# Rework of the attention side-work queue: block transposes held back around block moves, plus the opening products of the hidden layer reordered

A Trainium2 kernel in Tile, reviewed for correctness before it was run.

## The reference

~~~python
import numpy as np
import jax
import jax.numpy as jnp
def _softmax(x, axis=-1):
    return jax.nn.softmax(x, axis=axis)
def _gelu(x):
    return jax.nn.gelu(x, approximate=True)
def _silu(x):
    return jax.nn.silu(x)
def _sigmoid(x):
    return jax.nn.sigmoid(x)
def _layernorm(x, axis=-1, eps=1e-05):
    m = jnp.mean(x, axis=axis, keepdims=True)
    v = jnp.var(x, axis=axis, keepdims=True)
    return (x - m) / jnp.sqrt(v + eps)
def _scatter_add(tgt, idx, src, axis=0):
    return tgt.at[idx].add(src)
def _segment_sum(src, seg, n):
    return jax.ops.segment_sum(src, seg, n)
kernel_name = 'mk_decoder_postln_d1_seqx_r2_06634d'
def setup_inputs(seed: int=0):
    np.random.seed(seed)
    _w = jnp.asarray
    def _rec_inputs():
        import jax
        import jax.numpy as jnp
        _rk = jax.random.key(seed)
        x = 2.818e-05 + 1 * jax.random.normal(jax.random.fold_in(_rk, 1), (8, 512, 512), jnp.float32)
        _lenS = 512 - jax.random.randint(jax.random.fold_in(_rk, 7), (8,), 0, max(1, 512 // 4) + 1, jnp.int32)
        _lenS2 = 512 - jax.random.randint(jax.random.fold_in(_rk, 8), (8,), 0, max(1, 512 // 4) + 1, jnp.int32)
        _ctx_2048P = jax.random.normal(jax.random.fold_in(_rk, 11), (8, 16, 1024), jnp.float32)
        _ctx_2048c = jax.random.dirichlet(jax.random.fold_in(_rk, 511), 0.3 * jnp.ones((16,), jnp.float32), (8, 512))
        _ctx_2048t = jnp.einsum('bsk,bkd->bsd', _ctx_2048c, _ctx_2048P)
        _ctx_2048t = _ctx_2048t * jax.lax.rsqrt(jnp.mean(jnp.square(_ctx_2048t)) + 1e-12) * 0.953939
        ctx_2048 = -0.000125008 + 0.999885 * (_ctx_2048t + 0.3 * jax.random.normal(jax.random.fold_in(_rk, 611), (8, 512, 1024), jnp.float32))
        _validS = jnp.arange(512)[None, :] < _lenS[:, None]
        _validS2 = jnp.arange(512)[None, :] < _lenS2[:, None]
        _causal = jnp.tril(jnp.ones((512, 512), dtype=bool))
        mask_BxS2_fk1 = jnp.where(jnp.broadcast_to(_validS2[:, :], (8, 512)), 1.0, 0.0).astype(jnp.float32)
        return (x, ctx_2048, mask_BxS2_fk1)
    x, ctx_2048, mask_BxS2_fk1 = _rec_inputs()
    def _L0_attn_setup():
        import jax, jax.numpy as jnp
        import numpy as np
        T, B, E, H = (512, 2, 512, 16)
        D = E // H
        R = 2 * T - 1
        def _rel_shift(x):
            b, h, q, r = x.shape
            zp = jnp.zeros((b, h, q, 1), x.dtype)
            xp = jnp.concatenate([zp, x], axis=3)
            xp = xp.reshape(b, h, r + 1, q)[:, :, 1:, :]
            return xp.reshape(b, h, q, r)
        key = jax.random.key(seed)
        ks = jax.random.split(key, 8)
        std = (2.0 / (E + E)) ** 0.5
        return {'x': jax.random.normal(ks[0], (T, B, E), jnp.float32), 'pos': jax.random.normal(ks[1], (R, 1, E), jnp.float32), 'in_proj_weight': jax.random.normal(ks[2], (3 * E, E), jnp.float32) * std, 'in_proj_bias': jnp.zeros((3 * E,), jnp.float32), 'pos_proj_weight': jax.random.normal(ks[3], (E, E), jnp.float32) * std, 'pos_proj_bias': jnp.zeros((E,), jnp.float32), 'out_proj_weight': jax.random.normal(ks[4], (E, E), jnp.float32) * std, 'out_proj_bias': jnp.zeros((E,), jnp.float32), 'r_w_bias': jax.random.normal(ks[5], (H, D), jnp.float32) * 0.02, 'r_r_bias': jax.random.normal(ks[6], (H, D), jnp.float32) * 0.02}
    _L0_attn_all = _L0_attn_setup()
    _L0_attn_in = {k: v for k, v in _L0_attn_all.items() if k in ('pos', 'in_proj_weight', 'in_proj_bias', 'pos_proj_weight', 'pos_proj_bias', 'out_proj_weight', 'out_proj_bias', 'r_w_bias', 'r_r_bias')}
    del _L0_attn_all
    def _L0_xattn_setup():
        import jax, jax.numpy as jnp
        import numpy as np
        B, S, T = (32, 256, 256)
        SRC_SIZE, TGT_SIZE, OUT_SIZE, NUM_HEAD = (1024, 512, 512, 8)
        HEAD_DIM = OUT_SIZE // NUM_HEAD
        key = jax.random.key(seed)
        ks = jax.random.split(key, 12)
        src = jax.random.normal(ks[0], (B, S, SRC_SIZE), dtype=jnp.float32)
        tgt = jax.random.normal(ks[1], (B, T, TGT_SIZE), dtype=jnp.float32)
        src_mask = (jax.random.uniform(ks[2], (B, S)) > 0.3).astype(jnp.float32)
        src_mask = src_mask.at[:, 0].set(1.0)
        tgt_mask = (jax.random.uniform(ks[3], (B, T)) > 0.3).astype(jnp.float32)
        tgt_mask = tgt_mask.at[:, 0].set(1.0)
        def lin(k, out_f, in_f):
            return jax.random.normal(k, (out_f, in_f), dtype=jnp.float32) / np.sqrt(in_f)
        W_src = lin(ks[4], 2 * OUT_SIZE, SRC_SIZE)
        b_src = jnp.zeros((2 * OUT_SIZE,), jnp.float32)
        W_tgt = lin(ks[5], OUT_SIZE, TGT_SIZE)
        b_tgt = jnp.zeros((OUT_SIZE,), jnp.float32)
        W_out = lin(ks[6], OUT_SIZE, OUT_SIZE + TGT_SIZE)
        b_out = jnp.zeros((OUT_SIZE,), jnp.float32)
        return {'src': src, 'tgt': tgt, 'src_mask': src_mask, 'tgt_mask': tgt_mask, 'W_src': W_src, 'b_src': b_src, 'W_tgt': W_tgt, 'b_tgt': b_tgt, 'W_out': W_out, 'b_out': b_out}
    _L0_xattn_all = _L0_xattn_setup()
    _L0_xattn_in = {k: v for k, v in _L0_xattn_all.items() if k in ('W_src', 'b_src', 'W_tgt', 'b_tgt', 'W_out', 'b_out')}
    del _L0_xattn_all
    def _L0_ffn_setup():
        import jax, jax.numpy as jnp
        import numpy as np
        EXP_W, MAN_W = (4, 3)
        EXP_MAC, MAN_MAC = (5, 10)
        B, S, D = (8, 1024, 512)
        H = 4 * D
        def float_quantize(x, exp, man):
            bias = 2 ** (exp - 1) - 1
            min_exp = 1 - bias
            max_val = (2.0 - 2.0 ** (-man)) * 2.0 ** bias
            ax = jnp.abs(x)
            e = jnp.floor(jnp.log2(jnp.where(ax > 0, ax, 1.0)))
            e = jnp.maximum(e, float(min_exp))
            scale = jnp.exp2(e - man)
            q = jnp.round(x / scale) * scale
            q = jnp.where(jnp.abs(q) > max_val, jnp.sign(x) * jnp.inf, q)
            return jnp.where(ax == 0, x, q)
        key = jax.random.key(seed)
        k = jax.random.split(key, 5)
        return {'x': jax.random.normal(k[0], (B, S, D), dtype=jnp.float32), 'w1': jax.random.normal(k[1], (H, D), dtype=jnp.float32) * 0.02, 'b1': jax.random.normal(k[2], (H,), dtype=jnp.float32) * 0.02, 'w2': jax.random.normal(k[3], (D, H), dtype=jnp.float32) * 0.02, 'b2': jax.random.normal(k[4], (D,), dtype=jnp.float32) * 0.02}
    _L0_ffn_all = _L0_ffn_setup()
    _L0_ffn_in = {k: v for k, v in _L0_ffn_all.items() if k in ('w1', 'b1', 'w2', 'b2')}
    del _L0_ffn_all
    return {'x': x, 'ctx_2048': ctx_2048, 'mask_BxS2_fk1': mask_BxS2_fk1, 'L0_attn_pos': _L0_attn_in['pos'], 'L0_attn_in_proj_weight': _L0_attn_in['in_proj_weight'], 'L0_attn_in_proj_bias': _L0_attn_in['in_proj_bias'], 'L0_attn_pos_proj_weight': _L0_attn_in['pos_proj_weight'], 'L0_attn_pos_proj_bias': _L0_attn_in['pos_proj_bias'], 'L0_attn_out_proj_weight': _L0_attn_in['out_proj_weight'], 'L0_attn_out_proj_bias': _L0_attn_in['out_proj_bias'], 'L0_attn_r_w_bias': _L0_attn_in['r_w_bias'], 'L0_attn_r_r_bias': _L0_attn_in['r_r_bias'], 'L0_xattn_W_src': _L0_xattn_in['W_src'], 'L0_xattn_b_src': _L0_xattn_in['b_src'], 'L0_xattn_W_tgt': _L0_xattn_in['W_tgt'], 'L0_xattn_b_tgt': _L0_xattn_in['b_tgt'], 'L0_xattn_W_out': _L0_xattn_in['W_out'], 'L0_xattn_b_out': _L0_xattn_in['b_out'], 'L0_ffn_w1': _L0_ffn_in['w1'], 'L0_ffn_b1': _L0_ffn_in['b1'], 'L0_ffn_w2': _L0_ffn_in['w2'], 'L0_ffn_b2': _L0_ffn_in['b2']}
def reference(x, ctx_2048, mask_BxS2_fk1, L0_attn_pos, L0_attn_in_proj_weight, L0_attn_in_proj_bias, L0_attn_pos_proj_weight, L0_attn_pos_proj_bias, L0_attn_out_proj_weight, L0_attn_out_proj_bias, L0_attn_r_w_bias, L0_attn_r_r_bias, L0_xattn_W_src, L0_xattn_b_src, L0_xattn_W_tgt, L0_xattn_b_tgt, L0_xattn_W_out, L0_xattn_b_out, L0_ffn_w1, L0_ffn_b1, L0_ffn_w2, L0_ffn_b2):
    import jax
    import jax.numpy as jnp
    def _L0_attn_ref(x, pos, in_proj_weight, in_proj_bias, pos_proj_weight, pos_proj_bias, out_proj_weight, out_proj_bias, r_w_bias, r_r_bias):
        import jax, jax.numpy as jnp
        import numpy as np
        T, B, E, H = (512, 2, 512, 16)
        D = E // H
        R = 2 * T - 1
        def _rel_shift(x):
            b, h, q, r = x.shape
            zp = jnp.zeros((b, h, q, 1), x.dtype)
            xp = jnp.concatenate([zp, x], axis=3)
            xp = xp.reshape(b, h, r + 1, q)[:, :, 1:, :]
            return xp.reshape(b, h, q, r)
        t, b, e = x.shape
        h, d = r_w_bias.shape
        qkv = x @ in_proj_weight.T + in_proj_bias
        q, k, v = jnp.split(qkv, 3, axis=-1)
        q = q.reshape(t, b, h, d)
        k = k.reshape(t, b, h, d)
        v = v.reshape(t, b, h, d)
        p = (pos @ pos_proj_weight.T + pos_proj_bias).reshape(-1, h, d)
        scale = 1.0 / jnp.sqrt(jnp.asarray(d, x.dtype))
        ac = jnp.einsum('tbhd,sbhd->bhts', q + r_w_bias, k)
        bd = jnp.einsum('tbhd,rhd->bhtr', q + r_r_bias, p)
        bd = _rel_shift(bd)[..., :t]
        attn = jax.nn.softmax((ac + bd) * scale, axis=-1)
        ctx = jnp.einsum('bhts,sbhd->tbhd', attn, v).reshape(t, b, e)
        return ctx @ out_proj_weight.T + out_proj_bias
    def _L0_xattn_ref(src, tgt, src_mask, tgt_mask, W_src, b_src, W_tgt, b_tgt, W_out, b_out):
        import jax, jax.numpy as jnp
        import numpy as np
        B, S, T = (32, 256, 256)
        SRC_SIZE, TGT_SIZE, OUT_SIZE, NUM_HEAD = (1024, 512, 512, 8)
        HEAD_DIM = OUT_SIZE // NUM_HEAD
        b, s, _ = src.shape
        t = tgt.shape[1]
        src_trans = jnp.einsum('bsf,of->bso', src, W_src) + b_src
        tgt_trans = jnp.einsum('btf,of->bto', tgt, W_tgt) + b_tgt
        src_trans = src_trans * src_mask[:, :, None]
        tgt_trans = tgt_trans * tgt_mask[:, :, None]
        src_key, src_val = jnp.split(src_trans, 2, axis=2)
        k = src_key.reshape(b, s, NUM_HEAD, HEAD_DIM)
        v = src_val.reshape(b, s, NUM_HEAD, HEAD_DIM)
        q = tgt_trans.reshape(b, t, NUM_HEAD, HEAD_DIM)
        scores = jnp.einsum('bthd,bshd->bhts', q, k) / np.sqrt(HEAD_DIM)
        scores = jnp.where(src_mask[:, None, None, :] == 0, -jnp.inf, scores)
        attn = jax.nn.softmax(scores, axis=-1)
        tgt_update = jnp.einsum('bhts,bshd->bthd', attn, v).reshape(b, t, OUT_SIZE)
        cat_tgt = jnp.concatenate([tgt, tgt_update], axis=2)
        return jnp.einsum('btf,of->bto', cat_tgt, W_out) + b_out
    def _L0_ffn_ref(x, w1, b1, w2, b2):
        import jax, jax.numpy as jnp
        import numpy as np
        EXP_W, MAN_W = (4, 3)
        EXP_MAC, MAN_MAC = (5, 10)
        B, S, D = (8, 1024, 512)
        H = 4 * D
        def float_quantize(x, exp, man):
            bias = 2 ** (exp - 1) - 1
            min_exp = 1 - bias
            max_val = (2.0 - 2.0 ** (-man)) * 2.0 ** bias
            ax = jnp.abs(x)
            e = jnp.floor(jnp.log2(jnp.where(ax > 0, ax, 1.0)))
            e = jnp.maximum(e, float(min_exp))
            scale = jnp.exp2(e - man)
            q = jnp.round(x / scale) * scale
            q = jnp.where(jnp.abs(q) > max_val, jnp.sign(x) * jnp.inf, q)
            return jnp.where(ax == 0, x, q)
        h = jax.nn.relu(jnp.einsum('bsd,hd->bsh', x, w1) + b1)
        hq = float_quantize(h, EXP_W, MAN_W)
        wq = float_quantize(w2, EXP_W, MAN_W)
        bq = float_quantize(b2, EXP_MAC, MAN_MAC)
        out = jnp.einsum('bsh,dh->bsd', hq, wq) + bq
        out = float_quantize(out, EXP_MAC, MAN_MAC)
        return out
    x = _layernorm(x + _L0_attn_ref(x, L0_attn_pos, L0_attn_in_proj_weight, L0_attn_in_proj_bias, L0_attn_pos_proj_weight, L0_attn_pos_proj_bias, L0_attn_out_proj_weight, L0_attn_out_proj_bias, L0_attn_r_w_bias, L0_attn_r_r_bias), axis=-1)
    x = _layernorm(x + _L0_xattn_ref(ctx_2048, x, mask_BxS2_fk1, mask_BxS2_fk1, L0_xattn_W_src, L0_xattn_b_src, L0_xattn_W_tgt, L0_xattn_b_tgt, L0_xattn_W_out, L0_xattn_b_out), axis=-1)
    x = _layernorm(x + _L0_ffn_ref(x, L0_ffn_w1, L0_ffn_b1, L0_ffn_w2, L0_ffn_b2), axis=-1)
    return x
_drawn_inputs = setup_inputs
def setup_inputs(seed=0):
    import zlib
    import numpy as np
    out = dict(_drawn_inputs(seed))
    spreads = {'L0_attn_in_proj_bias': (0.0, 0.1),
     'L0_attn_pos_proj_bias': (0.0, 0.8),
     'L0_attn_out_proj_bias': (0.0, 0.1),
     'L0_xattn_b_src': (0.0, 0.1),
     'L0_xattn_b_tgt': (0.0, 0.689),
     'L0_xattn_b_out': (0.0, 0.1)}
    factors = {'L0_attn_r_w_bias': 7.683,
     'L0_attn_r_r_bias': 7.813,
     'L0_ffn_b1': 3.902,
     'L0_ffn_b2': 3.021}
    for name, (base, spread) in spreads.items():
        noise = np.random.default_rng([zlib.crc32(name.encode()), seed]).standard_normal(out[name].shape)
        drawn = base * np.exp(spread * noise) if base else spread * noise
        out[name] = jnp.asarray(drawn.astype(out[name].dtype))
    for name, factor in factors.items():
        out[name] = (out[name] * factor).astype(out[name].dtype)
    return out
~~~

## The kernel before

This version passed the check below.

Parts that the change does not touch are left out, as marked.

~~~python
import math
from contextlib import ExitStack
import concourse.bass as bass
import concourse.tile as tile
from concourse import bass_utils, mybir
from concourse.masks import make_identity
from concourse._compat import with_exitstack
F32 = mybir.dt.float32
F16 = mybir.dt.float16
F8 = mybir.dt.float8e4
AF = mybir.ActivationFunctionType
ALU = mybir.AluOpType
AX = mybir.AxisListType
PSUM = bass.MemoryType.PSUM
P = 128
E = 512
EC = E // P
T, NB, H1, D1 = 8, 512, 16, 32
NJ = NB // P
S, FS, H2, D2 = 512, 1024, 8, 64
FC = FS // P
ST = S // P
HID = 2048
HC = HID // P
EPS = 1e-5
MASKED = 1e30
FMAX = 3.4e38
C_BQR, C_BPOS, C_BK, C_BT, C_BV, C_BVS, C_BKI, C_RW, C_B1 = range(0, 36, 4)
NCOLS = C_B1 + HC
# ... lines 30 to 53 left out
):
# ... lines 55 to 57 left out
    const = ctx.enter_context(tc.tile_pool(name="const", bufs=1))
    ident = const.tile([P, P], F32, name="ident")
    make_identity(nc, ident)
    eps = const.tile([P, 1], F32, name="eps")
    nc.gpsimd.memset(eps, EPS)
    colv = const.tile([P, NCOLS], F32, name="colv")
    nc.sync.dma_start(colv, cols)
    maskcol = const.tile([P, T, ST], F32, name="maskcol")
# ... lines 66 to 68 left out
    dram = ctx.enter_context(
        tc.tile_pool(name="dram", bufs=1, space=bass.MemoryType.DRAM)
    )
    x1d = [dram.tile([NJ, P, E], F32, name=f"x1d{t}") for t in range(T)]
    w1d = [dram.tile([P, 7, 2, P], F32, name=f"w1d{n}") for n in range(HC // 2)]
    kd = [dram.tile([P, EC, S], F32, name=f"kd{t}") for t in range(T)]
    vd = [dram.tile([P, ST, E], F32, name=f"vd{t}") for t in range(T)]
    def load_row(pool, r, name):
        tl = pool.tile([P, E], F32, name=name)
        nc.sync.dma_start(tl, rows[r].partition_broadcast(P))
        return tl
    def stats_of(pool, mv, src, name):
        st = pool.tile([P, 6], F32, tag="bnst", name=f"st_{name}")
        nc.vector.bn_stats(st, src)
        nc.vector.bn_aggr(mv, st)
    def rstd_of(pool, mvs, n, name):
        sd = pool.tile([P, n], F32, tag="sd", name=f"sd_{name}")
        nc.scalar.activation(sd, mvs[:, :, 1], AF.Sqrt, bias=eps)
        rs = pool.tile([P, n], F32, tag="rs", name=f"rs_{name}")
# ... lines 88 to 104 left out
    big = ctx.enter_context(tc.tile_pool(name="big", bufs=1))
    def project_context(t, w_src, ct_of, ps_pool, ps_tag, st_pool, st_tag):
        def keys(o):
            ps = ps_pool.tile([P, S], F32, tag=ps_tag, name=f"psk{t}_{o}")
# ... lines 109 to 116 left out
            st = st_pool.tile([P, S], F32, tag=st_tag, name=f"kst{t}_{o}")
            nc.scalar.activation(st, ps, AF.Identity, bias=col(C_BK + o))
            nc.scalar.dma_start(kd[t][:, o, :], st)
        def values(s):
            ps = ps_pool.tile([P, E], F32, tag=ps_tag, name=f"psv{t}_{s}")
# ... lines 122 to 129 left out
            st = st_pool.tile([P, E], F32, tag=st_tag, name=f"vst{t}_{s}")
            nc.scalar.activation(st, ps, AF.Copy, scale=maskcol[:, t, s : s + 1])
            nc.scalar.dma_start(vd[t][:, s, :], st)
        return [lambda o=o: keys(o) for o in range(EC)] + [
            lambda s=s: values(s) for s in range(ST)
        ]
    with ExitStack() as ph:
        wa = ph.enter_context(tc.tile_pool(name="wa", bufs=1))
        w_in = wa.tile([P, EC, 3 * E], F32, name="w_in")
        w_o = wa.tile([P, EC, E], F32, name="w_o")
        gp = wa.tile([P, EC, H1, 15], F32, name="gp")
        gc = wa.tile([P, H1, 15], F32, name="gc")
        bo = wa.tile([P, E], F32, name="bo")
        ps_mm = ph.enter_context(tc.tile_pool(name="a_mm", bufs=2, space=PSUM))
        ps_bd = ph.enter_context(tc.tile_pool(name="a_bd", bufs=1, space=PSUM))
        ps_tr = ph.enter_context(tc.tile_pool(name="a_tr", bufs=1, space=PSUM))
        ps_o = ph.enter_context(tc.tile_pool(name="a_o", bufs=1, space=PSUM))
        ps_kv = ph.enter_context(tc.tile_pool(name="a_kv", bufs=3, space=PSUM))
# ... lines 148 to 151 left out
        with tc.tile_pool(name="setup", bufs=1) as sp:
            w_p = sp.tile([P, EC, E], F32, name="w_p")
            nc.scalar.dma_start(w_p, chunked(w_posT))
            pos = sp.tile([P, EC, 15], F32, name="pos")
            nc.scalar.dma_start(pos, chunked(posT)[:, :, 0:15])
            rr = sp.tile([P, EC], F32, name="rr")
            nc.scalar.dma_start(rr, rrc)
            wq = sp.tile([P, EC, E], F32, name="wq")
# ... lines 160 to 162 left out
            pz = sp.tile([P, EC, 4, 15], F32, name="pz")
            pzb = sp.tile([P, EC, 4, 15], F32, name="pzb")
            zb = sp.tile([P, EC, 4, 15], F32, name="zb")
            bsum = sp.tile([P, EC], F32, name="bsum")
# ... lines 167 to 172 left out
            bwr = sp.tile([P, EC], F32, name="bwr")
# ... lines 174 to 176 left out
            bqr = sp.tile([P, EC], F32, name="bqr")
# ... lines 178 to 180 left out
            for c in range(EC):
                pp = ps_kv.tile([P, 15], F32, tag="kv", name=f"pp{c}")
# ... lines 183 to 211 left out
            one = sp.tile([P, P], F32, name="one")
            nc.gpsimd.memset(one, 1.0)
            brep = sp.tile([P, P], F32, name="brep")
            brew = sp.tile([P, P], F32, name="brew")
            for c in range(EC):
                for e in range(EC):
                    pg = ps_kv.tile([P, 4, 15], F32, tag="kv", name=f"pg{c}_{e}")
# ... lines 219 to 227 left out
                pg = ps_kv.tile([P, 4, 15], F32, tag="kv", name=f"pc{c}")
# ... lines 229 to 239 left out
            pb = ps_o.tile([P, E], F32, tag="po", name="pbo")
# ... lines 241 to 252 left out
        xtp = ph.enter_context(tc.tile_pool(name="xtp", bufs=8))
        kvp = ph.enter_context(tc.tile_pool(name="kvp", bufs=1))
        qp = ph.enter_context(tc.tile_pool(name="qp", bufs=2))
        prp = ph.enter_context(tc.tile_pool(name="prp", bufs=1))
        rp = ph.enter_context(tc.tile_pool(name="rp", bufs=5))
        sm = ph.enter_context(tc.tile_pool(name="sma", bufs=2))
        cxp = ph.enter_context(tc.tile_pool(name="cxp", bufs=10))
        tcp = ph.enter_context(tc.tile_pool(name="tcp", bufs=5))
        kst = ph.enter_context(tc.tile_pool(name="kst", bufs=4))
        HH = H1 // 2
        HW = HH * D1
        def project(xt, part, name):
            ps = ps_mm.tile([P, E], F32, tag="mm", name=f"ps_{name}")
# ... lines 266 to 274 left out
        for j in range(NJ):
            k_all = kvp.tile([P, T, E], F32, tag="k", name=f"k{j}")
            v_all = kvp.tile([P, T, E], F32, tag="v", name=f"v{j}")
            sc = kvp.tile([P, T, P], F32, tag="sc", name=f"sc{j}")
            xts = []
            for t in range(T):
                xt = xtp.tile([P, EC, P], F32, tag="xt", name=f"xt{j}_{t}")
                nc.sync.dma_start(xt, xT[t, j])
                xts.append(xt)
                ps = project(xt, 1, f"k{j}_{t}")
                nc.scalar.copy(k_all[:, t, :], ps)
            for t in range(T):
                ps = project(xts[t], 0, f"q{j}_{t}")
                qw = qp.tile([P, E], F32, tag="qw", name=f"qw{j}_{t}")
                nc.vector.tensor_tensor(qw, ps, bqw, ALU.add)
                if t % 4 == 0:
                    bd = ps_bd.tile([P, 4, H1, T], F32, tag="bd", name=f"bd{j}_{t}")
# ... lines 292 to 299 left out
                for g in range(2):
                    fs = slice(g * HW, (g + 1) * HW)
                    pr = prp.tile([P, HH, T, D1], F32, tag="pr", name=f"pq{j}_{t}_{g}")
# ... lines 303 to 329 left out
            red = sm.tile([P, T * H1], F32, tag="red", name=f"mx{j}")
# ... lines 331 to 335 left out
            den = sm.tile([P, T * H1], F32, tag="red", name=f"den{j}")
            nc.vector.tensor_reduce(den, sc3, AX.X, ALU.add)
            rden = sm.tile([P, T * H1], F32, tag="rden", name=f"rden{j}")
# ... lines 339 to 342 left out
            for t in range(T):
                ao = qp.tile([P, E], F32, tag="ao", name=f"ao{j}_{t}")
                for g in range(2):
                    fs = slice(g * HW, (g + 1) * HW)
                    pr = prp.tile([P, T, HH, D1], F32, tag="pr", name=f"pv{j}_{t}_{g}")
# ... lines 348 to 364 left out
                pt = ps_tr.tile([P, E], F32, tag="tr", name=f"aot{j}_{t}")
# ... lines 366 to 368 left out
                aoT = qp.tile([P, E], F32, tag="aoT", name=f"aoT{j}_{t}")
                nc.scalar.copy(aoT, pt)
                po = ps_o.tile([P, E], F32, tag="po", name=f"po{j}_{t}")
# ... lines 372 to 379 left out
                xin = rp.tile([P, E], F32, tag="r", name=f"r{j}_{t}")
# ... lines 381 to 383 left out
                if t % 4 == 0:
                    mvs = sm.tile([P, 4, 2], F32, tag="mv1", name=f"mva{j}_{t}")
                    rts = []
                r = xin
                rts.append(r)
                nc.vector.tensor_tensor(r, po, r, ALU.add)
                stats_of(sm, mvs[:, t % 4, :], r, f"a{j}_{t}")
# ... lines 391 to 396 left out
        td = [
            [dram.tile([P, 5, W2], F32, name=f"td{t}_{f}") for f in range(HF)]
            for t in range(T - 1)
        ]
        def halves(part):
            w = big.tile([P, 7, HF, W2], F32, tag="big", name=f"w7{part}")
# ... lines 403 to 410 left out
        def context_of(t, part):
            lo, hi, tx = [], [], []
            for f in range(HF):
                a = cxp.tile([P, S], F32, tag="ct", name=f"cl{part}{t}_{f}")
                b = cxp.tile([P, S], F32, tag="ct", name=f"ch{part}{t}_{f}")
                x = tcp.tile([P, 3, W2], F32, tag="tx", name=f"tx{part}{t}_{f}")
                nc.sync.dma_start(b, ctxT[t, (HF + f) * P : (HF + f + 1) * P, :])
                if part == 0:
# ... lines 419 to 426 left out
                    nc.sync.dma_start(td[t][f][:, 2:5], x)
                else:
                    nc.sync.dma_start(a, td[t][f][:, 0:2])
                    nc.sync.dma_start(x, td[t][f][:, 2:5])
                lo.append(a)
                hi.append(b)
                tx.append(x)
            return lo, hi, tx
        for part in range(2):
            w7 = halves(part)
            for t in range(T - 1):
# ... lines 438 to 442 left out
                for i in range(2):
                    ps = slice(i * P, (i + 1) * P)
                    def product(bank, a, b, start):
                        for f in range(HF):
                            nc.tensor.matmul(
                                bank[:, first],
                                lhsT=w7[:, a, f, ps] if part == 0 else b[f][:, ps],
                                rhs=b[f] if part == 0 else w7[:, a, f, :],
                                start=start and f == 0,
                                stop=f == HF - 1,
                                skip_group_check=not start,
                            )
                    def bank(name):
                        return ps_kv.tile(
                            [P, S], F32, tag="kv", name=f"{name}{part}{t}_{i}"
                        )
                    st = [
                        kst.tile([P, S], F32, tag="st", name=f"st{part}{t}_{i}_{k}")
# ... lines 461 to 463 left out
                    for r in range(2):
                        for c in range(2):
                            k, q = (r, c) if part == 0 else (c, r)
                            at[r, c] = k, st[k][:, (first, second)[q]]
                    def put(r, c, src):
                        k, dst = at[r, c]
                        n = i + 2 * k
                        with tc.high_priority():
                            if part == 0:
                                nc.scalar.activation(
                                    dst, src[:, first], AF.Identity, bias=col(C_BK + n)
                                )
                            else:
                                nc.scalar.activation(
                                    dst,
# ... lines 479 to 482 left out
                    def add(r, c, src):
                        k, dst = at[r, c]
                        n = i + 2 * k
                        with tc.high_priority():
                            if part == 0:
                                nc.vector.tensor_tensor(dst, src[:, first], dst, ALU.add)
                            else:
                                nc.vector.scalar_tensor_tensor(
                                    dst,
# ... lines 492 to 500 left out
                    z = bank("pz")
                    product(z, S1, t1, True)
                    put(1, 1, z)
                    x = bank("px")
                    product(x, A11, b11, True)
                    add(0, 0, x)
                    product(x, S2, t2, False)
                    put(0, 1, x)
                    product(z, S4, b22, False)
                    add(0, 1, z)
                    product(x, S3, t3, False)
                    add(1, 1, x)
                    product(x, A22, t4, False)
                    put(1, 0, x)
                    for k in range(2):
                        d = (kd, vd)[part][t]
                        nc.scalar.dma_start(d[:, i + 2 * k, :], st[k])
    with ExitStack() as ph:
        def pool(name, bufs, **kw):
            return ph.enter_context(
                tc.tile_pool(name=name, bufs=bufs, reuse_waits="tile", **kw)
            )
        wb = pool("wb", 1)
        qx = pool("qx", 1)
        mp = pool("mp", 1)
        kvd = pool("kvd", 2)
        sp = pool("sp", 7)
        pbp = pool("pb", 1)
        ptp = pool("ptp", 1)
        sm = pool("smb", 4)
        ps_b = pool("b_b", 4, space=PSUM)
        ps_s = pool("b_s", 2, space=PSUM)
        def bank(name):
            return ps_b.tile([P, S], F32, tag="b", name=name)
        urgent, side = [], []
        credit = 0.0
        def settle(tag):
            for q in (urgent, side):
                while any(item[0] == tag for item in q):
                    q.pop(0)[2]()
        moves, later = [], []
        attended = 0
        def move():
            while moves and moves[0][0] <= attended:
                moves.pop(0)[1]()
            for item in later:
                item[0] -= 1
            while later and later[0][0] < 0:
                later.pop(0)[1]()
        def run(cost, step):
            nonlocal credit
            move()
            credit += 0.7 * cost
            while credit > 0 and (urgent or side):
                _, work, f = (urgent or side).pop(0)
                credit -= work
                f()
            credit = min(credit, 0.0)
            step()
        w_tgt = wb.tile([P, EC, E], F32, name="w_tgt")
        nc.sync.dma_start(w_tgt, chunked(w_tgtT))
        w_xo = wb.tile([P, 2 * EC, E], F32, name="w_xo")
        nc.sync.dma_start(w_xo, chunked(w_xoT))
        bxo = load_row(wb, R_BXO, "bxo")
        x1Ts = wb.tile([P, 2, EC, S], F32, name="x1Ts")
        w2q = wb.tile([P, HC, E], F8, name="w2q")
        b2q = wb.tile([P, E], F16, name="b2q")
        half = [slice(h * D2, (h + 1) * D2) for h in range(2)]
        x1, x1T, qT, uT, mb, mvb, kT, v, pb, pT, x2T, hq, mvc = ({} for _ in range(13))
        def load(t):
            mbc = mp.tile([P, S], F32, tag="mbc", name=f"mbc{t}")
            nc.sync.dma_start(mbc, mask[t].partition_broadcast(P))
            mq = mp.tile([P, S], F32, tag="mq", name=f"mq{t}")
            nc.gpsimd.tensor_scalar(mq, mbc, -1.0 / math.sqrt(D2), None, ALU.mult)
            mb[t] = mp.tile([P, S], F32, tag="mb", bufs=2, name=f"mb{t}")
            nc.gpsimd.tensor_scalar(mb[t], mbc, 0.0, MASKED, ALU.is_equal, ALU.mult)
            x1T[t] = x1Ts[:, t % 2]
            qT[t] = qx.tile([P, EC, S], F32, tag="qT", bufs=2, name=f"qTx{t}")
            return mq
        def load_x1(t):
            x1[t] = qx.tile([P, NJ, E], F32, tag="x1", bufs=4, name=f"x1{t}")
            nc.sync.dma_start(x1[t], x1d[t].rearrange("j p e -> p j e"))
        def load_k(t, c):
            kT[t, c] = kvd.tile([P, S], F32, tag="kT", name=f"kT{t}_{c}")
            nc.sync.dma_start(kT[t, c], kd[t][:, c, :])
        def load_v(t, c):
            v[t, c] = kvd.tile([P, ST, P], F32, tag="v", name=f"vx{t}_{c}")
            nc.sync.dma_start(v[t, c], vd[t][:, :, c * P : (c + 1) * P])
        def turn(dst, src, j, name):
            pt = bank(f"{name}_{j}").rearrange("p (e q) -> p e q", e=EC)
            for e in range(EC):
                nc.tensor.transpose(pt[:, e, :], src[:, j, e * P : (e + 1) * P], ident)
            nc.scalar.copy(dst[:, :, j * P : (j + 1) * P], pt)
        def queries(t, o, mq):
            ps = bank(f"psq{t}_{o}")
            for e in range(EC):
                nc.tensor.matmul(
                    ps,
                    lhsT=w_tgt[:, e, o * P : (o + 1) * P],
                    rhs=x1T[t][:, e, :],
                    start=(e == 0),
                    stop=(e == EC - 1),
                )
            nc.vector.scalar_tensor_tensor(
                qT[t][:, o, :], ps, col(C_BT + o), mq, ALU.add, ALU.mult
            )
        def scores(t, c, jj):
            prs, pss = [], []
            u = (t * EC + c) * 2 + jj
            settle(("e", u - 1))
            js = [2 * jj, 2 * jj + 1]
            for j in js:
                ps = ps_s.tile([P, 2, S], F32, tag="s", name=f"s{t}_{c}_{j}")
                for h in range(2):
                    nc.tensor.matmul(
                        ps[:, h, :],
                        lhsT=qT[t][half[h], c, j * P : (j + 1) * P],
                        rhs=kT[t, c][half[h], :],
                        start=True,
                        stop=True,
                    )
                pss.append(ps)
            p = u // 2 + 2
            if jj == 1 and p < T * EC:
                later.append([2, lambda: load_k(p // EC, p % EC)])
            def exponentials(i, h):
                j, ps, (nmax, den, _) = js[i], pss[i], small[i]
                pe = sp.tile([P, S], F32, tag="pe", name=f"pe{t}_{c}_{j}_{h}")
                nc.vector.tensor_tensor_reduce(
                    out=pe,
                    in0=ps[:, h, :],
                    in1=mb[t],
                    scale=1.0,
                    scalar=FMAX,
                    op0=ALU.add,
                    op1=ALU.min,
                    accum_out=nmax[:, h : h + 1],
                )
                nc.scalar.activation(
                    pe,
                    pe,
                    AF.Exp,
                    bias=nmax[:, h : h + 1],
                    scale=-1.0,
                    accum_out=den[:, h : h + 1],
                )
                prs.append(pe)
            def divide(i):
                _, den, rden = small[i]
                nc.vector.reciprocal(rden, den)
                for h in range(2):
                    pe = prs[2 * i + h]
                    nc.vector.tensor_scalar(
                        pe, pe, rden[:, h : h + 1], None, ALU.mult
                    )
            def turn_blocks(i):
                if i == 0 and jj == 0:
                    pb[t, c] = pbp.tile(
                        [P, 4, 2, ST, 2, 2, 32], F32, tag="pb", name=f"pb{t}_{c}"
                    )
                for h in range(2):
                    nc.vector.transpose(
                        pb[t, c][:, :, jj, :, h, i, :].rearrange("p a k e -> p k a e"),
                        prs[2 * i + h].rearrange("p (k a e) -> p k a e", a=4, e=32),
                    )
            def move_blocks():
                pT[t, c] = ptp.tile(
                    [P, 4, 2, ST, 2, 64], F32, tag="pT", name=f"pT{t}_{c}"
                )
                for i in range(4):
                    for a in range(4):
                        g = (a + i) % 4
                        nc.sync.dma_start(
                            pT[t, c][32 * a : 32 * a + 32, g],
                            pb[t, c][32 * g : 32 * g + 32, a].rearrange(
                                "p i k h j e -> p i k h (j e)"
                            ),
                        )
            small = [
                [
                    sm.tile([P, 2], F32, tag=n, name=f"{n}{t}_{c}_{j}")
                    for n in ("nmax", "den", "rden")
                ]
                for j in js
            ]
            for i, h in ((0, 0), (0, 1), (1, 0), (1, 1)):
                side.append((("e", u), 1.0, lambda i=i, h=h: exponentials(i, h)))
            for i in range(2):
                side.append((u, 1.2, lambda i=i: divide(i)))
            for i in range(2):
                side.append((u, 1.3, lambda i=i: turn_blocks(i)))
            if jj == 1:
                side.append((u, 0.0, lambda: moves.append((u // 2, move_blocks))))
        def attend(t, c):
            nonlocal attended
            settle((t * EC + c) * 2 + 1)
            move()
            attended += 1
            if c == 0:
                uT[t] = qx.tile([P, EC, S], F32, tag="uT", name=f"uT{t}")
            av = bank(f"av{t}_{c}")
            for s in range(ST):
                for h in range(2):
                    nc.tensor.matmul(
                        av[half[h], :],
                        lhsT=v[t, c][:, s, half[h]],
                        rhs=pT[t, c][:, :, :, s, h].rearrange("p g i q -> p (g i) q"),
                        start=(s == 0),
                        stop=(s == ST - 1),
                    )
            nc.scalar.copy(
                uT[t][:, c, :].rearrange("p (j g e) -> p g j e", j=NJ, g=4),
                av.rearrange("p (g j e) -> p g j e", g=4, j=NJ),
            )
        def project_out(t, j):
            r = x1[t][:, j, :]
            if j == 0:
                mvb[t] = sm.tile([P, NJ, 2], F32, tag="mv", name=f"mvb{t}")
            nc.gpsimd.tensor_tensor(r, r, bxo, ALU.add)
            js = slice(j * P, (j + 1) * P)
            po = bank(f"pox{t}_{j}")
            for e in range(EC):
                nc.tensor.matmul(
                    po, lhsT=x1T[t][:, e, js], rhs=w_xo[:, e, :], start=(e == 0), stop=False
                )
            for e in range(EC):
                nc.tensor.matmul(
                    po,
                    lhsT=uT[t][:, e, js],
                    rhs=w_xo[:, EC + e, :],
                    start=False,
# ... lines 732 to 735 left out
        def normalize_x2(t):
            rs = []
            urgent.append(
                (("x2", t), 1.0, lambda: rs.append(rstd_of(sm, mvb[t], NJ, f"b{t}")))
            )
            for i in range(NJ):
                y = x1[t][:, i, :]
                urgent.append(
                    (("x2", t), 0.7, lambda i=i, y=y: normalize(y, y, mvb[t], rs[0], i))
                )
        W = S // 2
        HH2 = HC // 2
        RING = 3
        def turn_x2(t, j):
            if j == 0:
                settle(("x2", t))
                x2T[t] = qx.tile([P, EC, S], F32, tag="x2T", name=f"x2T{t}")
            turn(x2T[t], x1[t], j, f"x2tr{t}")
# ... lines 754 to 763 left out
                return
            lo, hi = slice(n * P, (n + 1) * P), slice((n + HH2) * P, (n + HH2 + 1) * P)
            w1c = chunked(w1T)
            nc.sync.dma_start(w[:, A11], w1c[:, 0:2, lo])
            nc.sync.dma_start(w[:, A12], w1c[:, 2:4, lo])
            nc.sync.dma_start(w[:, S3], w1c[:, 0:2, hi])
            nc.sync.dma_start(w[:, A22], w1c[:, 2:4, hi])
            sums_of_a(nc.gpsimd, w)
            nc.sync.dma_start(w1d[n], w)
        def hidden_steps(t):
            x, y, z, tm2 = {}, {}, {}, {}
            def product(ps, n, a, b, start):
                for e in range(2):
                    nc.tensor.matmul(
                        ps[:, 0:W],
                        lhsT=ring[:, (t * HH2 + n) % RING, a, e, :],
                        rhs=b[:, e, :],
                        start=start and e == 0,
                        stop=e == 1,
                        skip_group_check=not start,
                    )
            def b(i, k):
                return x2T[t][:, 2 * i : 2 * i + 2, k * W : (k + 1) * W]
            def p2(n):
                y[n] = bank(f"hy{t}_{n}")
                product(y[n], n, A12, b(1, 0), True)
                nc.scalar.copy(tmp[:, n % 2, 0:W], y[n][:, 0:W])
            def p5(n):
                z[n] = bank(f"hz{t}_{n}")
                product(z[n], n, S1, tx[:, 0], True)
                tm2[n] = sm.tile([P, W], F32, tag="tm2", bufs=2, name=f"tm2_{t}_{n}")
                nc.scalar.copy(tm2[n], z[n][:, 0:W])
            def begin():
                tag, bufs = ("qT", 2) if t == T - 1 else ("hq", 1)
                hq[t] = qx.tile([P, HC, S], F8, tag=tag, bufs=bufs, name=f"hq{t}")
                p2(0)
                p5(0)
            def p13(n):
                x[n] = bank(f"hx{t}_{n}")
                product(x[n], n, A11, b(0, 0), True)
                product(z[n], n, S4, b(1, 1), False)
                c11 = tmp[:, n % 2, 0:W]
                nc.vector.tensor_tensor(c11, x[n][:, 0:W], c11, ALU.add)
            def p6(n):
                if t * HH2 + n + 2 < T * HH2:
                    load_w1(t * HH2 + n + 2)
                product(x[n], n, S2, tx[:, 1], False)
                nc.scalar.copy(tmp[:, n % 2, W:S], x[n][:, 0:W])
                if n + 1 < HH2:
                    p2(n + 1)
                c12 = tmp[:, n % 2, W:S]
                nc.vector.tensor_tensor(c12, z[n][:, 0:W], c12, ALU.add)
            def relu(n, qs, src):
                nc.scalar.activation(
                    hq[t][:, n, qs], src, AF.Relu, bias=col(C_B1 + n), saturate=False
                )
            def p7(n):
                product(x[n], n, S3, b(0, 1), False)
                nc.vector.tensor_tensor(tm2[n], x[n][:, 0:W], tm2[n], ALU.add)
                if n + 1 < HH2:
                    p5(n + 1)
                relu(n, slice(0, S), tmp[:, n % 2])
            def p4(n):
                product(x[n], n, A22, tx[:, 2], False)
                relu(n + HH2, slice(0, W), x[n][:, 0:W])
                relu(n + HH2, slice(W, S), tm2[n])
            steps = of(1.7, begin)
            for n in range(HH2):
                steps += of(1.7, p13, n) + of(1.7, p6, n) + of(1.7, p7, n)
                steps += [(0.9, True, lambda n=n: p4(n))]
            return steps
        def finish(t, j, n, part=0, parts=1, block=None):
            if j % n == 0 and part == 0:
                mvc[t] = sm.tile([P, n, 2], F32, tag="mv", name=f"mvc{t}_{j}")
            if part == 0:
                o_bank[j] = block or bank(f"o{t}_{j}")
            po = o_bank[j]
            for c in range(HC * part // parts, HC * (part + 1) // parts):
# ... lines 842 to 850 left out
            o16 = sm.tile([P, E], F16, tag="o16", bufs=2, name=f"o16_{t}_{j}")
# ... lines 852 to 855 left out
            if j % n == n - 1:
                rs = []
                def scale_of():
                    rs.append(rstd_of(sm, mvc[t], n, f"c{t}_{j}"))
                def store(i):
                    k = j - n + 1 + i
# ... lines 862 to 864 left out
                    nc.sync.dma_start(out[n0 : n0 + P, :], y)
                side.append((("y", t), 1.0, scale_of))
                for i in range(n):
                    side.append((("y", t), 0.7, lambda i=i: store(i)))
        o_bank = {}
        w2f = []
        def stage(q):
            w2f.append(qx.tile([P, HC // 4, E], F32, tag="hq", name=f"w2f{q}"))
# ... lines 873 to 882 left out
        def bias_out(e, brep):
            if e == 0:
                pbo.append(bank("pbx"))
            nc.tensor.matmul(
                pbo[0],
# ... lines 888 to 892 left out
            if e == EC - 1:
                nc.vector.tensor_tensor(bxo, bxo, pbo[0], ALU.add)
                b2f = sp.tile([P, E], F32, tag="pe", name="b2f")
                nc.sync.dma_start(b2f, rows[R_B2].partition_broadcast(P))
                side.append((("b2", 0), 0.5, lambda: nc.vector.tensor_copy(b2q, b2f)))
        ring = tx = tmp = None
        def take_ring():
            nonlocal ring, tx, tmp
            ffn = big.tile([P, FC * 2 * E], F32, tag="big", name="ffn")
            at = 0
            def part(*shape):
                nonlocal at
                n = math.prod(shape)
                names = "abcd"[: len(shape)]
# ... lines 907 to 916 left out
            load_w1(1)
        def of(cost, f, *a):
            return [(cost, False, lambda: f(*a))]
        def weave(dense, attention):
            dense, attention = list(dense), list(attention)
            left = sum(c for c, _, _ in dense)
            weights = sum(w for _, _, _, w in attention)
            nd, gap = 0, 0.0
            while dense or attention:
                ready = attention and (not dense or attention[0][1] <= nd)
                if ready and (not dense or gap <= 0.0 or (dense[0][1] and gap < 1.5)):
                    cost, _, step, w = attention.pop(0)
                    gap = w * left / weights
                    weights -= w
                else:
                    cost, _, step = dense.pop(0)
                    left -= cost
                    gap -= cost
                    nd += 1
                run(cost, step)
        units = [(t, c, jj) for t in range(T) for c in range(EC) for jj in range(2)]
        def attend_next(t, c):
            attend(t, c)
            p = t * EC + c + 2
            if p < T * EC:
                later.append([2, lambda: load_v(p // EC, p % EC)])
        def attention_of(t, begun, projected, queried):
            steps = []
            for u in range(1, 2 * EC + 1):
                if u < 2 * EC or t + 1 < T:
                    n = units[t * 2 * EC + u]
                    need = queried if u == 2 * EC else begun + (u > 1 or t == 0)
                    steps += [[2.0, need, lambda n=n: scores(*n), 1.0]]
                if u % 2 == 1 and u > (1 if t == 0 else 3):
                    steps[-1][3] -= 0.7
                    f = lambda c=u // 2 - 1: attend_next(t, c)
                    weight = 2.2 if u == 2 * EC - 1 and t + 1 == T else 0.7
                    steps += [(3.8, projected, f, weight)]
            return steps
        ET = mybir.EngineType
        with tc.manual_schedule(engines={ET.PE, ET.DVE, ET.Activation, ET.SP}):
# ... lines 958 to 968 left out
            for t in range(T):
                dense = []
                begun = projected = 0
                if t + 1 < T:
                    mq = load(t + 1)
                    load_x1(t + 1)
                    turns = [
                        of(0.6, lambda j=j: turn(x1T[t + 1], x1[t + 1], j, f"xtr{t + 1}"))
                        for j in range(NJ)
                    ]
                    asked = [of(3.5, queries, t + 1, o, mq) for o in range(EC)]
                    asked[0] = [(3.5, True, asked[0][0][2])]
                else:
                    turns = asked = [[]] * EC
                if t == 0:
                    w_src = big.tile([P, FC, 2 * E], F32, tag="big", name="w_src")
# ... lines 985 to 987 left out
                    ct = [
                        qx.tile([P, FC // 2, S], F32, tag="x2T", name="ct7a"),
                        qx.tile([P, FC // 2, S], F32, tag="x1", bufs=4, name="ct7b"),
# ... lines 991 to 996 left out
                    pieces = project_context(
                        T - 1,
                        w_src,
                        lambda f: ct[f // (FC // 2)][:, f % (FC // 2), :],
                        ps_b,
                        "b",
# ... lines 1003 to 1009 left out
                    one = sp.tile([P, P], F32, tag="pe", name="one_b")
                    brep = sp.tile([P, EC, P], F32, tag="pe", name="brep_b")
# ... lines 1012 to 1018 left out
                    queried = len(dense)
                else:
                    def values_of(t):
                        return of(3.8, attend_next, t, EC - 1)
                    out4 = [of(6.9, project_out, t - 1, j) for j in range(NJ)]
                    done = [of(3.5, finish, t - 2, j, NJ) for j in range(NJ)]
                    early = NJ if t + 1 < T else NJ // 2
                    first = sum(done[: early - 1], [])
                    second = done[early - 1]
# ... lines 1028 to 1036 left out
                    dense += turns[2] + turns[3] + of(3.8, attend_next, t, 0) + asked[0]
                    rest = asked[1:-1] if t + 1 < T else done[early:]
                    dense += of(0.0, normalize_x2, t - 1) + sum(rest, [])
                    for j in range(NJ):
# ... lines 1041 to 1053 left out
            for j in (2, 3):
                def quarter(j, i):
                    block = ps_s.tile([P, 2, S], F32, tag="s", name=f"ol{j}")[
                        :, 0
                    ] if i == 0 else None
                    finish(T - 2, j, NJ, i, 4, block)
                for i in range(4):
                    gaps += of(0.9, quarter, j, i)
            for cost, gap, step in hidden_steps(T - 1):
                if gap:
                    last += [gaps.pop(0)]
                last += [(cost, gap, step)]
            for j in range(NJ):
                last += of(3.5, finish, T - 1, j, 1)
            for cost, _, step in last:
                run(cost, step)
            settle(("y", T - 1))
def _layout(a):
    import numpy as np
# ... lines 1073 to 1125 left out
def kernel(**inputs):
# ... lines 1127 to 1136 left out
    for name, a in _layout(given).items():
        arrays[f"in_{name}_dram"] = a
        args.append(
            nc.dram_tensor(
# ... lines 1141 to 1143 left out
    args.append(nc.dram_tensor("out_0_dram", (T * NB, E), F32, kind="ExternalOutput").ap())
# ... lines 1145 to 1149 left out
~~~

## The change

The vector block transposes of a new attention chunk write the single `pb` buffer, which the previous chunk's block-move DMAs are still reading. The change keeps those transposes out of the vector stream while a move is pending or was issued less than `MOVE` cost units ago. Exponentials, divides and normalisations run in the meantime, and the fourth exponential of a unit forces out the previous unit's transposes so that the seven `pe` slots suffice. The hidden layer now opens with `p5(0)` before `p2(0)`, so the product that later accumulates is copied out earlier.

~~~diff
--- before.py
+++ after.py
@@ -532,30 +532,42 @@
         ps_s = pool("b_s", 2, space=PSUM)
         def bank(name):
             return ps_b.tile([P, S], F32, tag="b", name=name)
         urgent, side = [], []
-        credit = 0.0
+        credit = clock = 0.0
+        moved = -99.0
+        MOVE = 15.0
         def settle(tag):
             for q in (urgent, side):
                 while any(item[0] == tag for item in q):
                     q.pop(0)[2]()
         moves, later = [], []
         attended = 0
         def move():
+            nonlocal moved
             while moves and moves[0][0] <= attended:
                 moves.pop(0)[1]()
+                moved = clock
             for item in later:
                 item[0] -= 1
             while later and later[0][0] < 0:
                 later.pop(0)[1]()
         def run(cost, step):
-            nonlocal credit
+            nonlocal credit, clock
             move()
+            clock += cost
             credit += 0.7 * cost
-            while credit > 0 and (urgent or side):
-                _, work, f = (urgent or side).pop(0)
-                credit -= work
-                f()
+            while credit > 0:
+                free = urgent + side
+                held = moves or clock < moved + MOVE
+                if held and any(item[0][0] == "t" for item in free):
+                    free = [item for item in free if item[0][0] not in "tT"]
+                if not free:
+                    break
+                q = urgent if urgent else side
+                q.remove(free[0])
+                credit -= free[0][1]
+                free[0][2]()
             credit = min(credit, 0.0)
             step()
         w_tgt = wb.tile([P, EC, E], F32, name="w_tgt")
         nc.sync.dma_start(w_tgt, chunked(w_tgtT))
@@ -623,8 +635,11 @@
             p = u // 2 + 2
             if jj == 1 and p < T * EC:
                 later.append([2, lambda: load_k(p // EC, p % EC)])
             def exponentials(i, h):
+                if i + h == 2:
+                    settle(("t", u - 1))
+                    settle(("T", u - 1))
                 j, ps, (nmax, den, _) = js[i], pss[i], small[i]
                 pe = sp.tile([P, S], F32, tag="pe", name=f"pe{t}_{c}_{j}_{h}")
                 nc.vector.tensor_tensor_reduce(
                     out=pe,
@@ -685,16 +700,16 @@
             ]
             for i, h in ((0, 0), (0, 1), (1, 0), (1, 1)):
                 side.append((("e", u), 1.0, lambda i=i, h=h: exponentials(i, h)))
             for i in range(2):
-                side.append((u, 1.2, lambda i=i: divide(i)))
+                side.append((("d", u), 1.2, lambda i=i: divide(i)))
             for i in range(2):
-                side.append((u, 1.3, lambda i=i: turn_blocks(i)))
+                side.append((("t" if jj == 0 else "T", u), 1.3, lambda i=i: turn_blocks(i)))
             if jj == 1:
-                side.append((u, 0.0, lambda: moves.append((u // 2, move_blocks))))
+                side.append((("T", u), 0.0, lambda: moves.append((u // 2, move_blocks))))
         def attend(t, c):
             nonlocal attended
-            settle((t * EC + c) * 2 + 1)
+            settle(("T", (t * EC + c) * 2 + 1))
             move()
             attended += 1
             if c == 0:
                 uT[t] = qx.tile([P, EC, S], F32, tag="uT", name=f"uT{t}")
@@ -795,10 +810,10 @@
                 nc.scalar.copy(tm2[n], z[n][:, 0:W])
             def begin():
                 tag, bufs = ("qT", 2) if t == T - 1 else ("hq", 1)
                 hq[t] = qx.tile([P, HC, S], F8, tag=tag, bufs=bufs, name=f"hq{t}")
+                p5(0)
                 p2(0)
-                p5(0)
             def p13(n):
                 x[n] = bank(f"hx{t}_{n}")
                 product(x[n], n, A11, b(0, 0), True)
                 product(z[n], n, S4, b(1, 1), False)
~~~

## The check

The check is the build for the chip, then a run in the instruction-level simulator with its race detector on. The run must end, and the outputs must be finite and agree with the reference within bounds. The ways it can end:

A. it passes
B. a data race: two accesses to the same memory (SBUF, PSUM or DRAM) that nothing orders, a PSUM bank conflict among them
C. a semaphore race: a wait that different increments can meet, or an increment or clear that is not ordered with a wait and can change what the wait sees
D. deadlock or hang: instructions wait on each other for ever, whether the build finds the cycle, the simulator stops, or the run times out
E. NaN or inf turns up in an output or on the way
F. wrong values: finite, but they differ from the reference by more than the check allows
G. a read of memory that was never written or still holds another tile's data, or an access out of bounds
H. the build refuses the kernel: no space, an operand or instruction that the hardware rules do not allow, or a check of the builder such as low-precision accumulation
I. the chip stops the program with an error

## The review, before the run

PE, DVE, Activation and SP run in traced order here. The change therefore matters through trace order: data dependencies, and slots whose release comes later on the same engine.

**Queue mechanics.** All visible tags are tuples led by a string, so `item[0][0]` works and `"x2"`, `"y"`, `"b2"`, `"e"` and `"d"` all pass `not in "tT"`. `q.remove(free[0])` compares lambdas by identity, so it removes the intended item. Urgent items are never filtered, so `q` matches `free[0]`. Each pass removes one item or breaks, so the loop ends.

**Order within a chunk.** The filter drops `t` and `T` together whenever a `t` is queued, so `T(u+1)` cannot overtake `t(u)`, which creates `pb[t, c]`. Divides stay in FIFO order behind their exponentials and ahead of their transposes. `attend` settles `("T", 2k+1)`, which includes the zero-cost `moves.append`, and then calls `move()`. So `pT` is written before the matmuls read it.

**`pb`, one slot.** `t(2k)` waits on the DMAs of `move_blocks(k-1)`.
- `T(2k-1)` is traced no later than the fourth exponential of unit 2k.
- `scores(2k+1)` settles `("e", 2k)`, and the next `run` starts with `move()`.
- The settle inside the fourth exponential of unit 2k+1 is therefore traced after the move, provided `attended >= k-1`.
- The old FIFO traced `t(2k)` before any exponential of unit 2k+1, so this edge is only relaxed.

**`pe`, seven slots.** In steady state unit u holds four and unit u+1 takes three. Only (1,1) satisfies `i + h == 2`, and there `settle(("t", u - 1))` and `settle(("T", u - 1))` put the four releases ahead of the eighth tile. That is exactly seven.

**Least trusted place: `pe` at t == 0.** `one_b`, `brep_b` and `b2f` share the tag. The old order needed at most 4+3 slots. Now a live `brep_b` plus 4+2 fills the pool, and the third exponential, (1,0), would wait for `bias_out` on PE. If that lies behind a later `scores`, which needs both `ps_s` tiles back, the wait closes a cycle. `b2f` carries the same danger, because its release is a DVE copy queued behind the exponentials.

It takes three things: a hold in force, (1,0) traced before the held `t`, and the scratch tile still live. The first hold starts only once `move_blocks(0)` is pending, since `moved = -99.0`. A rough count at t=0, with context pieces of about 7 units taken first, gives these spans:
- First hold: about 31.6 to 46.6. Unit 3's exponentials start after it.
- Second hold: about 58 to 73. `scores(5)` ends near 69, so (1,0) of unit 5 falls close to the edge.

A `settle(("e", u - 1))` from `scores` pops the transposes first and is harmless. The dense order is not shown, so this stays open. From t=1 no visible code adds another `pe` user.

**Small tiles.** `nmax`, `den` and `rden` have four slots and two are used per unit. Divides are never held, so unit u's are released before unit u+2 writes.

**Late side work.** `y` stores on SP must precede the `load_x1` that reuses their slot. They are not held, and two following `scores` calls force them out. The final `settle(("y", T - 1))` flushes the rest.

**`p5(0)` before `p2(0)`.** Both stay inside `begin`, with separate banks from four. `z[0]` opens with `start` and is copied to `tm2[0]` before `S4` accumulates. The Trainium skill's PSUM page says an opening matmul clears the accumulate bits of its bank and quadrants; the two groups have different banks. `tx` and `x2T` were already needed by this step.

**Numerics and races.** No arithmetic, shape or access pattern changes, and tile dependencies follow the new trace order.

The steady-state slot count is exact and the forced settles sit where the eighth tile would appear. The remaining exposure is the scratch sharing at t=0.

Chances: A 0.58, B 0.02, C 0.01, D 0.33, E 0.01, F 0.02, G 0.01, H 0.02, I 0.00.

Forecast: A

## The result

The version deadlocked.

~~~text
DeadlockException: Deadlock detected!
Tile pe0_1_3_0_4515 (needed by I-4516, InstCustomDveAnt from kernel.py::644) is waiting for a slot of tag 'pe' of pool 'sp' (bufs=7); all of that tag's slots are held by brep_b_4346, pe0_1_0_0_4462, pe0_1_0_1_4465, pe0_1_1_0_4468, pe0_1_1_1_4471, pe0_1_2_0_4509, pe0_1_2_1_4512.
Tile w2f2_4555 (needed by I-4556, InstDMACopy from kernel.py::888) is waiting for a slot of tag 'hq' of pool 'qx' (bufs=1); all of that tag's slots are held by w2f1_4438.
Tile s0_2_1_4598 (needed by I-4599, InstMatmult from kernel.py::627) is waiting for a slot of tag 's' of pool 'b_s' (bufs=2); all of that tag's slots are held by s0_1_3_4477, s0_2_0_4595.
If the tiles on a line above must be live at the same time, raise bufs= for their tag or give some of them another tag.
  line 1160, in kernel: with tile.TileContext(nc) as tc:
~~~

## The repair

A later version passed the same check. Against the failing version:

~~~diff
--- before.py
+++ after.py
@@ -630,19 +630,19 @@
                         rhs=kT[t, c][half[h], :],
                         start=True,
                         stop=True,
                     )
                 pss.append(ps)
             p = u // 2 + 2
             if jj == 1 and p < T * EC:
                 later.append([2, lambda: load_k(p // EC, p % EC)])
             def exponentials(i, h):
-                if i + h == 2:
+                if i + h == (2 if t else 0):
                     settle(("t", u - 1))
                     settle(("T", u - 1))
                 j, ps, (nmax, den, _) = js[i], pss[i], small[i]
                 pe = sp.tile([P, S], F32, tag="pe", name=f"pe{t}_{c}_{j}_{h}")
                 nc.vector.tensor_tensor_reduce(
                     out=pe,
                     in0=ps[:, h, :],
                     in1=mb[t],
                     scale=1.0,
~~~

## Why

**Which exponential waits.** `pe0_1_3_0` is t=0, c=1, j=3, h=0. The unit is u = (0·4 + 1)·2 + 1 = 3. Its `js` is [2, 3], so this is (i, h) = (1, 0), the third exponential of unit 3. The slots of tag `pe` hold `brep_b`, the four tiles of unit 2 (j = 0, 1) and the first two of unit 3 (j = 2). That is 1 + 4 + 2 = 7, and the pool is `sp = pool("sp", 7)`.

**Why unit 2's tiles are still held.** A `pe` tile is last read by the `nc.vector.transpose` in `turn_blocks`. Before the change the queue was FIFO, so unit 2's transposes were traced ahead of any exponential of unit 3. Now `free = [item for item in free if item[0][0] not in "tT"]` lets `run` take exponentials past them while a hold is in force. Between one `scores` or `attend` and the next, the only settle that forces transposes is the one under `if i + h == 2:`, which is true for (1, 1) alone. So (1, 0) can be traced before them, with 4 + 2 tiles live. That fits seven slots only if no other tile uses the tag, and at t == 0 the scratch tile `brep_b` does.

**The cycle, in code order.**
1. `brep_b` takes its slot (4346).
2. The vector engine reaches the third exponential of unit 3 (I-4516), which needs an eighth slot. DVE is in the `manual_schedule` set, so its later work stays behind this. Six of the seven holders are released only by that later vector work.
3. `scores` of unit 4 is traced afterwards. Its second tile `s0_2_1` (I-4599) needs a slot of `b_s`, held by `s0_1_3` and `s0_2_0`. `s0_1_3` is read by exponentials (1, 0) and (1, 1) of unit 3, which are the stuck instruction and one traced after it on DVE. The PE therefore waits for DVE.
4. The seventh holder, `brep_b`, needs its last reader. The report fits a reader on the PE behind I-4599, most likely a `bias_out` matmul. This is inferred from the report, because those lines are left out.

`scores(4)` itself did not cause the order. Its `settle(("e", u - 1))` pops from the front and would have taken unit 2's transposes first. I-4516 was therefore traced by the filtered pick in `run`.

The second message, `w2f2` waiting for `w2f1` in tag `hq`, is a stalled DMA. On the reading above, the DVE–PE cycle closes without it. What releases `w2f1` is not shown.

**The repair.** `if i + h == (2 if t else 0):` moves the forced settle at t == 0 to (0, 0), before the unit's first `pe` tile. The four releases of unit u−1 then precede unit u's writes on DVE. The demand from `pe` becomes at most four, which leaves three slots for scratch. For t ≥ 1 the point stays at (1, 1) and the count stays at 4 + 3 = 7.

This cures the cycle rather than hiding it. It restores the old order between transposes and exponentials at t == 0, where the scratch tiles shown share the tag. The check still runs, and the later version passed it. That version keeps `MOVE`, the filter, the new tags and the `p5(0)`/`p2(0)` swap. The swap has no part in the fault.

**Not settled.** The exact trace position of each `bias_out` is not shown, nor the clock at which the first hold began. Raising `bufs` of `sp` to eight might also break the cycle; not run.

## On a chip

The build stops, so no program reaches a chip. If the same engine orders and waits were issued, VectorE would wait for a release behind TensorE's stalled matmul and TensorE for a release behind VectorE's stalled reduce; the Trainium skill's "Debugging Trainium Hangs" page names an unsatisfiable set of semaphore waits as a cause of a hang. This rests on that page and the code; not run.

## The review in hindsight

The review described the fault almost exactly: "Now a live `brep_b` plus 4+2 fills the pool, and the third exponential, (1,0), would wait for `bias_out` on PE." It left the point open but weighed it with a rough clock: "First hold: about 31.6 to 46.6. Unit 3's exponentials start after it." It gave D 0.33 and chose A.

That clock assumed when `move_blocks(0)` is traced, although the dense order is not shown. The run has (1, 0) of unit 3 inside a hold.

Visible lines were enough to distrust the estimate. `scores(3)` settles `("e", 2)`, which pops any remaining `("T", 1)` items and their `moves.append` first. The first move may thus be stamped as late as the next `run`. From there, of the side items shown, two divides and two exponentials, 4.4 of side work, precede (1, 0). At 0.7 per cost unit that is about 6.3 units, well inside `MOVE = 15.0`.

No line forced unit 2's transposes ahead of (1, 0) while `brep_b` was live. The suspicion was weighed by an estimate, not settled by a line of code.

## What to carry to other kernels

When a change lets queued work overtake the instructions that free a pool's slots, recount the worst case for every user of that tag, including scratch tiles that borrow it during one phase. A forced settle that leaves exactly `bufs` tiles live has no slot to spare, so check what else can hold one at that point and what releases it. If avoiding a deadlock depends on a cost clock falling the right way, treat it as unsafe until a line in the code forces the order.
